# A change to a kernel

A Trainium2 kernel in Tile for eight cores. Each change is traced through the code before it is run; then its result is given, and at the end why.

## The inputs

From the reference program:

~~~python
kernel_name = 'mk_seq_postln_d1_jaxref_r8_38e36b'
~~~

The reference program's inputs, by name, type and shape, before any split over the cores:

~~~text
L0_attn_x: bfloat16 [32, 256, 128]
L0_attn_in_proj_w: bfloat16 [512, 128]
L0_attn_in_proj_b: bfloat16 [512]
L0_attn_conv_w: bfloat16 [256, 1, 4]
L0_attn_conv_b: bfloat16 [256]
L0_attn_A_log: bfloat16 [256, 16]
L0_attn_B_param: bfloat16 [256, 16]
L0_attn_C_param: bfloat16 [256, 16]
L0_attn_log_dt: bfloat16 [256]
L0_attn_out_proj_w: bfloat16 [128, 256]
L0_attn_out_proj_b: bfloat16 [128]
L0_ffn_shared_w1: bfloat16 [256, 128]
L0_ffn_shared_w2: bfloat16 [128, 256]
L0_ffn_expert_w1: bfloat16 [8, 256, 128]
L0_ffn_expert_w2: bfloat16 [8, 128, 256]
L0_ffn_router_w: bfloat16 [8, 128]
L0_ffn_ln_gamma: bfloat16 [128]
L0_ffn_ln_beta: bfloat16 [128]
~~~

## The kernel

This version passes the check below.

~~~python
import concourse.bass as bass
from concourse import mybir
from concourse.libnrt import PhysicalAddress, get_dma_mask_from_physical, logical_to_physical_core_id
from concourse.masks import make_identity
BF = mybir.dt.bfloat16
F32 = mybir.dt.float32
ALU = mybir.AluOpType
ACTF = mybir.ActivationFunctionType
AX = mybir.AxisListType.X
PSUM = bass.MemoryType.PSUM
SHARD = ("core_a", "core_b", "hbm")
EPS = 1e-5
def input_shard_spec():
    return {
        "L0_attn_x": (SHARD, None, None),
        "L0_attn_A_log": (SHARD, None),
        "L0_attn_B_param": (SHARD, None),
        "L0_attn_C_param": (SHARD, None),
        "L0_attn_log_dt": (SHARD,),
        "L0_ffn_expert_w1": (SHARD, None, None),
        "L0_ffn_expert_w2": (SHARD, None, None),
    }
def kernel(tc, ins, outs):
    nc = tc.nc
    with (
        tc.sbuf_pool(name="cst", bufs=1) as cp,
        tc.sbuf_pool(name="wk", bufs=2) as wk,
        tc.tile_pool(name="psz", bufs=3, space=PSUM) as psz,
        tc.tile_pool(name="psa", bufs=2, space=PSUM) as psa,
        tc.tile_pool(name="psm", bufs=2, space=PSUM) as psm,
        tc.manual_schedule(),
        nc.allow_non_contiguous_dma(reason="small parameter vectors, toeplitz reads"),
    ):
        _body(tc, nc, ins, outs[0], cp, wk, psz, psa, psm)
def _body(tc, nc, ins, out, cp, wk, psz, psa, psm):
    A = {k.replace("L0_attn_", "").replace("L0_ffn_", ""): v for k, v in ins.items()}
    def sb(shape, dt, name):
        return cp.tile(shape, dt, name=name)
    EWall = sb([128, 8, 4, 128], BF, "EWall")
    U = [sb([128, 1024], BF, f"U{c}") for c in range(2)]
    Yr = [sb([128, 4, 256], BF, f"Yr{i}") for i in range(2)]
    OUTg = [sb([128, 8, 2, 128], BF, f"OUTg{b}") for b in range(4)]
    kpar = sb([4, 4, 128], BF, "kpar")
    ldt = sb([4, 8], BF, "ldt")
    xs = sb([128, 4, 2, 128], BF, "xs")
    wx = sb([128, 2, 2, 128], BF, "wx")
    cw = sb([128, 2, 4], BF, "cw")
    cb = sb([128, 2], BF, "cb")
    ib = sb([128, 2], BF, "ib")
    ibr = sb([128, 8], BF, "ibr")
    gb = sb([128, 2], BF, "gb")
    wq = sb([128, 2, 4, 128], BF, "wq")
    opw = sb([128, 256], BF, "opw")
    rw = sb([8, 128], BF, "rw")
    bo = sb([128, 1], BF, "bo")
    ipw = A["in_proj_w"]
    warm = sb([128, 512], BF, "warm")
    ident = sb([128, 128], BF, "ident")
    tau = sb([128, 64], F32, "tau")
    xT = sb([128, 4, 259], BF, "xT")
    ones1 = sb([1, 1], BF, "ones1")
    kmask = sb([128, 4, 2], F32, "kmask")
    hm2 = sb([128, 2], F32, "hm2")
    tri = sb([128, 64], BF, "tri")
    onesm = sb([128, 128], BF, "onesm")
    mhalf = sb([128, 8], F32, "mhalf")
    e1c = sb([128, 1], F32, "e1c")
    vidx = sb([128, 4, 8], F32, "vidx")
    chunks = [(0, 2), (2, 1), (3, 1)]
    hc = sb([128, 8, 128], BF, "hc")
    gbf = sb([128, 2], F32, "gbf")
    mv = sb([128, 8], F32, "mv")
    s = sb([128, 8], F32, "s")
    s1 = sb([128, 8], F32, "s1")
    C = [dict() for _ in chunks]
    H = [dict(), dict()]
    ph, phw = {}, {}
    def evac(b, eng):
        (nc.scalar.copy if eng == "act" else nc.vector.tensor_copy)(
            hc[:, 2 * b:2 * b + 2].rearrange("p t d -> p (t d)"), prv[b][:])
    def stats_act(b):
        for t in range(2):
            sq = wk.tile([128, 128], BF, name="sqa", tag="sqa")
            nc.scalar.activation(sq[:], prv[b][:, 128 * t:128 * t + 128], ACTF.Square, scale=128 ** -0.5,
                                 accum_out=mv[:, 2 * b + t:2 * b + t + 1])
    E1 = EPS * EPS / (1 + EPS)
    def stats(b):
        for t in range(2):
            sq = wk.tile([128, 128], BF, name="sq", tag="sq")
            p = hc[:, 2 * b + t, :]
            nc.vector.tensor_tensor_reduce(sq[:], p, p, 1.0 / 128, 0.0, ALU.mult, ALU.add, mv[:, 2 * b + t:2 * b + t + 1])
    def spow(b, nb):
        r = slice(2 * b, 2 * b + 2 * nb)
        nc.gpsimd.tensor_scalar(s[:, r], mv[:, r], E1, None, ALU.add)
        nc.gpsimd.tensor_tensor(s[:, r], s[:, r], mhalf[:, 0:2 * nb], ALU.pow)
    def s1pow():
        nc.gpsimd.tensor_scalar(s1[:], mv[:], EPS, None, ALU.add)
        nc.gpsimd.tensor_tensor(s1[:], s1[:], mhalf[:], ALU.pow)
    dgs = {}
    def ln1_dg(b):
        for t in (2 * b, 2 * b + 1):
            dgs[t] = wk.tile([128, 128], BF, name="dg", tag="dg", bufs=8)
            nc.vector.tensor_scalar(dgs[t][:], ident[:], s[:, t:t + 1], None, ALU.mult)
    def ln1_mm(b):
        if b == 1:
            t_ = [psm.tile([128, 128], F32, name="ph", tag="m"), psa.tile([128, 128], F32, name="ph", tag="r", bufs=2)]
            ph[b] = [x[:] for x in t_]
        else:
            t_ = psm.tile([128, 2, 128], F32, name="ph", tag="m")
            ph[b] = [t_[:, 0, :], t_[:, 1, :]]
            phw[b] = t_[:].rearrange("p t k -> p (t k)")
        for i in range(2):
            nc.tensor.matmul(ph[b][i], hc[:, 2 * b + i, :], dgs[2 * b + i][:], start=True, stop=True)
    hT = [sb([128, 512], BF, f"hT{h}") for h in range(2)]
    def ln1_hT(b, eng):
        dst = hT[b // 2][:, 256 * (b % 2):256 * (b % 2) + 256]
        for d, src in [(dst, phw[b])] if b in phw else [(dst[:, 128 * i:128 * i + 128], ph[b][i]) for i in range(2)]:
            if eng == "act":
                nc.scalar.activation(d, src, ACTF.Identity, bias=gbf[:, 1:2], scale=gbf[:, 0:1])
            else:
                nc.vector.tensor_scalar(d, src, gbf[:, 0:1], gbf[:, 1:2], ALU.mult, ALU.add)
    def logits(h):
        d = H[h]
        d["pl"] = psm.tile([128, 4, 8], F32, name="pl", tag="m")
        for t in range(4):
            nc.tensor.matmul(d["pl"][:, t, :], hT[h][:, t * 128:(t + 1) * 128], rwT[:], start=True, stop=True)
    def route_a(h):
        d = H[h]
        lm = sb([128, 4], F32, f"lm{h}")
        nc.vector.tensor_reduce(lm[:], d["pl"][:], AX, ALU.max)
        nc.vector.tensor_tensor(dl[:, 4 * h:4 * h + 4], d["pl"][:], lm[:].unsqueeze(2).broadcast_to([128, 4, 8]), ALU.subtract)
    def route_b(h):
        d = H[h]
        vv = sb([128, 4, 8], F32, f"vv{h}")
        d["v"] = sb([128, 4], BF, f"v{h}")
        nc.vector.scalar_tensor_tensor(vv[:], dl[:, 4 * h:4 * h + 4], 0.0, vidx[:], ALU.is_ge, ALU.mult)
        nc.vector.tensor_reduce(d["v"][:], vv[:], AX, ALU.max)
    def spread_mm(h):
        d = H[h]
        if h == 0:
            d["pv"] = [psa.tile([128, 256], F32, name="pv", tag="r", bufs=2), psz.tile([128, 256], F32, name="pv", tag="z")]
        else:
            d["pv"] = [psm.tile([128, 256], F32, name="pv", tag="m") for _ in range(2)]
        for t in range(4):
            nc.tensor.matmul(d["pv"][t // 2][:, (t % 2) * 128:(t % 2) * 128 + 128],
                             d["v"][:, t:t + 1].broadcast_to([128, 128]), ident[:], start=True, stop=True)
    vb = [sb([128, 512], BF, f"vb{h}") for h in range(2)]
    def spread(h, engs="da"):
        for i in range(2):
            (nc.vector.tensor_copy if engs[i] == "d" else nc.scalar.copy)(vb[h][:, 256 * i:256 * i + 256],
                                                                         H[h]["pv"][i][:])
    gs = sb([128, 8], F32, "gs")
    ge = sb([128, 8], F32, "ge")
    xg = sb([128, 8], F32, "xg")
    dl = sb([128, 8, 8], F32, "dl")
    th = sb([128, 8, 8], F32, "th")
    den = sb([128, 8, 8], F32, "den")
    x1g = sb([128, 8, 128], BF, "x1g")
    sx = sb([128, 8, 128], BF, "sx")
    def gate_a():
        nc.scalar.activation(th[:], dl[:], ACTF.Tanh, scale=-0.5)
        nc.gpsimd.tensor_scalar(den[:], th[:], 1.0, None, ALU.add)
        nc.gpsimd.tensor_scalar(th[:], th[:], -1.0, 1.0, ALU.mult, ALU.add)
    def gate_b():
        nc.vector.reciprocal(den[:], den[:])
        nc.gpsimd.tensor_tensor(th[:], th[:], den[:], ALU.mult)
    def gate_c():
        nc.vector.tensor_reduce(gs[:], th[:], AX, ALU.add)
        nc.gpsimd.tensor_tensor(xg[:], gs[:], s1[:], ALU.mult)
        for t in range(8):
            nc.gpsimd.tensor_scalar(x1g[:, t, :], hc[:, t, :], xg[:, t:t + 1], None, ALU.mult)
            if t == 3:
                nc.gpsimd.tensor_tensor(ge[:], gs[:], gs[:], ALU.mult)
                nc.gpsimd.tensor_scalar(ge[:], ge[:], EPS, None, ALU.mult)
    def mix(h, ts):
        for t in ts:
            nc.vector.scalar_tensor_tensor(sx[:, 4 * h + t, :], H[h]["pS"][:, t, :], gs[:, 4 * h + t:4 * h + t + 1],
                                           x1g[:, 4 * h + t, :], ALU.mult, ALU.add)
    def mix_mm(c):
        b0, nb = chunks[c]
        if c == 2:
            for t in range(2):
                nc.tensor.matmul(C[c]["pRt"][t][:], ident[:], sx[:, 2 * b0 + t, :], start=False, stop=False)
            return
        nc.tensor.matmul(C[c]["pR"][:].rearrange("p t k -> p (t k)"), ident[:],
                         sx[:, 2 * b0:2 * b0 + 2 * nb].rearrange("p t k -> p (t k)"), start=False, stop=False)
    def final_a(c):
        d = C[c]
        b0, nb = chunks[c]
        n = 2 * nb
        st = sb([128, n, 6], F32, f"st{c}")
        ag = sb([128, n, 2], F32, f"ag{c}")
        d["rs"] = sb([128, n], F32, f"rs{c}")
        d["OUT"] = sb([128, n, 128], BF, f"OUT{c}")
        for t in range(n):
            nc.vector.bn_stats(st[:, t, :], d["pR"][:, t, :])
        for t in range(n):
            nc.vector.bn_aggr(ag[:, t, :], st[:, t, :])
        nc.gpsimd.tensor_tensor(d["rs"][:], ag[:, :, 1], ge[:, 2 * b0:2 * b0 + n], ALU.add)
        nc.gpsimd.tensor_tensor(d["rs"][:], d["rs"][:], mhalf[:, 0:n], ALU.pow)
    def final_b(c, t, eng):
        d = C[c]
        if eng == "act":
            nc.scalar.mul(d["OUT"][:, t, :], d["pR"][:, t, :], d["rs"][:, t:t + 1])
        else:
            nc.vector.tensor_scalar(d["OUT"][:, t, :], d["pR"][:, t, :], d["rs"][:, t:t + 1], None, ALU.mult)
    def final_last():
        d = C[2]
        b0 = chunks[2][0]
        st = sb([128, 2, 6], F32, "stl")
        ag = sb([128, 2, 2], F32, "agl")
        sd = sb([128, 2], F32, "sdl")
        d["OUT"] = sb([128, 2, 128], BF, "OUT2")
        for t in range(2):
            nc.vector.bn_stats(st[:, t, :], d["pRt"][t][:])
        for t in range(2):
            nc.vector.bn_aggr(ag[:, t, :], st[:, t, :])
            nc.scalar.activation(sd[:, t:t + 1], ag[:, t, 1:2], ACTF.Sqrt, bias=ge[:, 2 * b0 + t:2 * b0 + t + 1])
        nc.vector.reciprocal(sd[:], sd[:])
        nc.scalar.mul(d["OUT"][:, 0, :], d["pRt"][0][:], sd[:, 0:1])
        nc.vector.tensor_scalar(d["OUT"][:, 1, :], d["pRt"][1][:], sd[:, 1:2], None, ALU.mult)
    ov = out.rearrange("(r b) (p t) d -> b p r (t d)", b=4, t=2)
    def send(c, i):
        b = chunks[c][0] + i
        src = C[c]["OUT"][:, 2 * i:2 * i + 2].rearrange("p t d -> p (t d)")
        got = OUTg[b][:].rearrange("p r t d -> p r (t d)")
        for arm in tc.SwitchCoreId([mybir.EngineType.Pool, mybir.EngineType.SP]):
            rank = arm.logical % 8
            phys = [logical_to_physical_core_id(arm.logical - rank + r, arm.node_id_4) for r in range(8)]
            if rank:
                to = PhysicalAddress.from_phys(phys[0], node_id=arm.node_id_4)
                co.remote_dma(got[:, rank], src, remote_sem=co.sems[b], pid=to.pnc, routing_id=to.rid,
                              dma_engine_mask=get_dma_mask_from_physical(arm.pa.phys, phys[0]))
            else:
                if b == 0:
                    co.wait_entry_barrier(synchronizes=[OUTg[0][:]])
                inc = sum(bin(get_dma_mask_from_physical(phys[r], phys[0])).count("1") for r in range(1, 8))
                nc.sync.dma_start(out=ov[b][:, 0], in_=src)
                co.wait_inc(co.sems[b], inc, acquire=[OUTg[b][:]])
                nc.sync.dma_start(out=ov[b][:, 1:8], in_=got[:, 1:8])
    if True:
        nc.vector.memset(warm[:], 0.0)
        nc.vector.memset(ones1[:], 1.0)
        nc.sync.dma_start(out=xs[:].rearrange("p b t d -> p b (t d)"),
                          in_=A["x"].rearrange("b (p t) d -> p b (t d)", t=2))
        nc.gpsimd.dma_start(out=ldt[:], in_=A["log_dt"].rearrange("(h g r) -> g r h", h=2, g=4))
        def kload(eng, i, name):
            src = A[name].rearrange("(h g r) n -> g r h n", h=2, g=4)
            eng.dma_start(out=kpar[:, i, :].rearrange("g (r h n) -> g r h n", r=4, h=2), in_=src)
        kload(nc.scalar, 0, "A_log")
        nc.scalar.dma_start(out=cw[:].rearrange("p c t -> p (c t)"),
                            in_=A["conv_w"].rearrange("(p c) o t -> p (c o t)", c=2))
        nc.sync.dma_start(out=wx[:, 0].rearrange("p c k -> p (c k)"),
                            in_=ipw[0:256, :].rearrange("(p c) k -> p (c k)", c=2))
        make_identity(nc, ident[:])
        nc.gpsimd.iota(tau[:], [[1, 64]], base=0, channel_multiplier=0, allow_small_or_imprecise_dtypes=True)
        nc.gpsimd.memset(xT[:, :, 0:3], 0.0)
        cctx = tc.collective(replica_groups=[list(range(8))], sems=5,
                             shared_outs=[EWall[:], U[0][:], U[1][:], Yr[0][:], Yr[1][:]])
        with cctx as cc:
            nc.sync.dma_start(out=ib[:], in_=A["in_proj_b"][0:256].rearrange("(p c) -> p c", c=2))
            nc.sync.dma_start(out=cb[:], in_=A["conv_b"].rearrange("(p c) -> p c", c=2))
            kload(nc.sync, 1, "B_param")
            kload(nc.sync, 2, "C_param")
            nc.gpsimd.memset(kmask[:], 1.0)
            nc.gpsimd.affine_select(out=kmask[:], in_=kmask[:], pattern=[[-32, 4], [-16, 2]], base=0,
                                    channel_multiplier=1, compare_op=ALU.is_ge, fill=0.0)
            nc.gpsimd.affine_select(out=kmask[:], in_=kmask[:], pattern=[[32, 4], [16, 2]], base=15,
                                    channel_multiplier=-1, compare_op=ALU.is_ge, fill=0.0)
            nc.vector.tensor_copy(kpar[:, 3, :].rearrange("g (c n) -> g c n", n=16),
                                  ldt[:].unsqueeze(2).broadcast_to([4, 8, 16]))
            opb = sb([128, 8, 4, 32], BF, "opb")
            b2 = sb([128, 8], F32, "b2")
            nc.sync.dma_start(out=wx[:, 1], in_=ipw[256:512, :].rearrange("(c p) k -> p c k", c=2))
            for o, (n1, n2) in enumerate((("expert_w1", "expert_w2"), ("shared_w1", "shared_w2"))):
                w1 = A[n1]
                w2 = A[n2]
                if o == 0:
                    w1 = w1.rearrange("e f d -> (e f) d")
                    w2 = w2.rearrange("e f d -> (e f) d")
                nc.sync.dma_start(out=wq[:, o, 0:2, :], in_=w1.rearrange("(h p) d -> p h d", h=2))
                nc.sync.dma_start(out=wq[:, o, 2:4, :].rearrange("p h d -> p (h d)"), in_=w2[:, :])
                if o == 0:
                    nc.sync.dma_start(out=opw[:], in_=A["out_proj_w"][:, :])
            for b in range(4):
                nc.sync.dma_start(out=ibr[32 * b:32 * b + 32, :],
                                  in_=A["in_proj_b"][256:512].rearrange("(r i j) -> j r i", r=8, i=8))
            nc.sync.dma_start(out=rw[:], in_=A["router_w"][:, :])
            nc.sync.dma_start(out=bo[:], in_=A["out_proj_b"].rearrange("(p o) -> p o", o=1))
            nc.sync.dma_start(out=gb[:, 0:1], in_=A["ln_gamma"].rearrange("(p o) -> p o", o=1))
            nc.sync.dma_start(out=gb[:, 1:2], in_=A["ln_beta"].rearrange("(p o) -> p o", o=1))
            def warmup(n, cols=512):
                pwm = psa.tile([128, 512], F32, name="pwm", tag="r", bufs=2)
                for _ in range(n):
                    nc.tensor.matmul(pwm[:, 0:cols], warm[:, 0:128], warm[:, 0:cols], start=True, stop=True)
            warmup(32, 96)
            kp2 = psm.tile([128, 4, 4], BF, name="kp2", tag="m")
            for i in (0, 3):
                nc.tensor.transpose(kp2[:, i, :], kpar[:, i, :], ident[0:4, 0:4])
            rate = sb([128, 4], F32, "rate")
            edt = sb([128, 4], F32, "edt")
            wgt = sb([128, 4], F32, "wgt")
            idh = ident[:].rearrange("p (r h a) -> p h r a", r=8, h=2)
            idm = sb([128, 2, 64], BF, "idm")
            nc.gpsimd.tensor_copy(idm[:].rearrange("p h (r a) -> p h r a", r=8), idh)
            kps = sb([128, 4, 4], F32, "kps")
            nc.vector.tensor_reduce(hm2[:], kmask[:].rearrange("p r h -> p h r"), AX, ALU.add)
            nc.vector.tensor_copy(kps[:, 0::3, :], kp2[:, 0::3, :])
            nc.vector.tensor_tensor(rate[:], kps[:, 0, :], kps[:, 3, :], ALU.add)
            nc.scalar.activation(rate[:], rate[:], ACTF.Exp)
            nc.scalar.activation(edt[:], kps[:, 3, :], ACTF.Exp)
            kE = sb([128, 4, 256], BF, "kE")
            kF = sb([128, 4, 64], F32, "kF")
            kx = sb([128, 4, 4], F32, "kx")
            nc.gpsimd.tensor_tensor(kF[:], rate[:].unsqueeze(2).broadcast_to([128, 4, 64]),
                                    tau[:].unsqueeze(1).broadcast_to([128, 4, 64]), ALU.mult)
            tdum = sb([1, 1], BF, "tdum")
            cwF = sb([128, 2, 4], F32, "cwF")
            diag = sb([128, 2, 4, 128], BF, "diag")
            nc.vector.tensor_copy(cwF[:], cw[:])
            def diags(ct, ks=range(4)):
                for k in ks:
                    nc.vector.tensor_scalar(diag[:, ct, k], ident[:], cwF[:, ct, k:k + 1], None, ALU.mult)
            diags(0)
            diags(1, (0,))
            cwf = sb([128, 2, 4], F32, "cwf")
            bu = sb([128, 2], F32, "bu")
            pc = sb([128, 2, 3], F32, "pc")
            nc.gpsimd.tensor_tensor(cwf[:], cw[:], ib[:].unsqueeze(2).broadcast_to([128, 2, 4]), ALU.mult)
            nc.gpsimd.tensor_copy(pc[:, :, 2:3], cwf[:, :, 0:1])
            nc.gpsimd.tensor_tensor(pc[:, :, 1:2], cwf[:, :, 0:1], cwf[:, :, 1:2], ALU.add)
            nc.gpsimd.tensor_tensor(pc[:, :, 0:1], pc[:, :, 1:2], cwf[:, :, 2:3], ALU.add)
            nc.gpsimd.tensor_tensor(bu[:], pc[:, :, 0], cwf[:, :, 3], ALU.add)
            nc.gpsimd.tensor_tensor(bu[:], bu[:], cb[:], ALU.add)
            nc.gpsimd.memset(tri[:], 1.0)
            for h in range(2):
                nc.gpsimd.affine_select(out=tri[64 * h:64 * h + 64], in_=tri[64 * h:64 * h + 64], pattern=[[1, 64]],
                                        base=-63, channel_multiplier=1, compare_op=ALU.is_ge, fill=0.0)
            nc.gpsimd.memset(onesm[:], 1.0 / 128)
            nc.gpsimd.memset(mhalf[:], -0.5)
            nc.gpsimd.memset(e1c[:], E1)
            WT = sb([128, 2, 4, 128], BF, "WT")
            W2T = sb([128, 8, 4, 8], BF, "W2T")
            pws = {}
            def wtap(ct):
                pws[ct] = (psm.tile([128, 2, 128], F32, name="pw", tag="m"),
                           psa.tile([128, 2, 128], F32, name="pw", tag="r", bufs=2))
                for i in range(2):
                    nc.tensor.matmul(pws[ct][i][:], wx[:, 0, ct, :], diag[:, ct, 2 * i:2 * i + 2], start=True, stop=True)
            def wcopy(ct, halves=(0, 1)):
                for i in halves:
                    nc.vector.tensor_copy(WT[:, ct, 2 * i:2 * i + 2], pws[ct][i][:])
            pxs = {}
            def xtrans(bp):
                px = pxs[bp] = psz.tile([128, 2, 2, 128], BF, name="px", tag="z")
                for b in range(2):
                    for tt in range(2):
                        nc.tensor.transpose(px[:, b, tt, :], xs[:, 2 * bp + b, tt, :], ident[:])
            def xcopy(bp, eng):
                (nc.scalar.copy if eng == "act" else nc.vector.tensor_copy)(xT[:, 2 * bp:2 * bp + 2, 3:259].rearrange("k b (p t) -> k b p t", t=2),
                                      pxs[bp][:].rearrange("k b t p -> k b p t"))
            xtrans(0)
            warmup(1)
            xcopy(0, "act")
            for j, c in enumerate((64.0, 128.0, 192.0, -63.0)):
                nc.scalar.activation(kx[:, j], rate[:], ACTF.Exp, scale=c)
            nc.scalar.activation(kF[:], kF[:], ACTF.Exp)
            nc.scalar.activation(tdum[:], ones1[:], ACTF.Silu)
            wtap(0)
            xtrans(1)
            kp3 = psa.tile([128, 2, 4], BF, name="kp3", tag="s", bufs=1)
            for i in (1, 2):
                nc.tensor.transpose(kp3[:, i - 1, :], kpar[:, i, :], ident[0:4, 0:4])
            wcopy(0)
            xcopy(1, "dve")
            diags(1, (1,))
            nc.vector.tensor_tensor(wgt[:], edt[:], kp3[:, 0, :], ALU.mult)
            sc = sb([128, 2, 3], F32, "sc")
            hs = sb([128, 2, 3], F32, "hs")
            nhs = sb([128, 2, 3], F32, "nhs")
            EW = sb([128, 2, 4, 128], BF, "EW")
            qa = [sb([128, 4, 128], BF, f"qa{o}") for o in range(2)]
            qb = [sb([128, 4, 128], BF, f"qb{o}") for o in range(2)]
            def quant1(o, js):
                for j in js:
                    lo, hi = ((0, 1), (1, 2), (2, 4))[j]
                    ab = wk.tile([128, 2, 128], BF, name="ab", tag="ab")
                    nc.scalar.activation(ab[:, 0:hi - lo], wq[:, o, lo:hi, :], ACTF.Abs,
                                         accum_out=sc[:, o, j:j + 1])
            def quant1v(o, js):
                if 0 in js:
                    nc.vector.tensor_reduce(sc[:, o, 0:2], wq[:, o, 0:2, :], AX, ALU.add, apply_absolute_value=True)
                else:
                    nc.vector.tensor_reduce(sc[:, o, 2:3], wq[:, o, 2:4, :].rearrange("p h d -> p (h d)"), AX, ALU.add,
                                            apply_absolute_value=True)
            def quant2():
                nc.gpsimd.tensor_scalar(sc[:, :, 0:2], sc[:, :, 0:2], 1.0 / 128, EPS, ALU.mult, ALU.max)
                nc.gpsimd.tensor_scalar(sc[:, :, 2:3], sc[:, :, 2:3], 1.0 / 256, EPS, ALU.mult, ALU.max)
                nc.gpsimd.tensor_scalar(hs[:], sc[:], 0.5, None, ALU.mult)
                nc.gpsimd.tensor_scalar(nhs[:], sc[:], -0.5, None, ALU.mult)
            def quant3(o, j, eng=None):
                lo, hi = ((0, 1), (1, 2), (2, 4))[j]
                for q_, thr, op in ((qa, hs, ALU.is_gt), (qb, nhs, ALU.is_lt)):
                    e = nc.vector if q_ is qa else nc.gpsimd
                    if eng in (None, e):
                        e.tensor_scalar(q_[o][:, lo:hi, :], wq[:, o, lo:hi, :], thr[:, o, j:j + 1], sc[:, o, j:j + 1],
                                        op, ALU.mult)
            cen = sb([128, 128], BF, "cen")
            neg = sb([128, 2, 128], BF, "neg")
            pes = {}
            def quant_mm(o):
                pe = pes[o] = (psa.tile([128, 4, 128], F32, name="pe", tag="r", bufs=2) if o == 0 else
                               psz.tile([128, 4, 128], F32, name="pe", tag="z"))
                for j in range(4):
                    nc.tensor.matmul(pe[:, j, :], qa[o][:, j, :], ident[:] if j < 2 else cen[:], start=True, stop=False)
                    nc.tensor.matmul(pe[:, j, :], qb[o][:, j, :], neg[:, j // 2], start=False, stop=True)
            def quant_ev(o):
                nc.scalar.copy(EW[:, o], pes[o][:])
            u = [sb([128, 4, 256], BF, f"u{c}") for c in range(2)]
            T = [sb([128, 8, 256], BF, f"T{q}") for q in range(2)]
            pTs = {}
            def kmm(q, rgs):
                for rg in rgs:
                    pool, tag = ((psa, "r"), (psm, "m"))[rg // 2]
                    pT = pTs[q, rg] = pool.tile([128, 2, 256], F32, name="pT", tag=tag, bufs=2)
                    for ii in range(2):
                        g = 2 * q + ii
                        nc.tensor.matmul(pT[:, ii, :], klhs[32 * rg:32 * rg + 32, g].rearrange("p h s -> p (h s)"),
                                         kE[32 * rg:32 * rg + 32, g, :], start=True, stop=True, tile_position=(32 * rg, 0))
            def kev(q, rg, eng):
                if eng == "act":
                    nc.scalar.copy(T[q][:, rg::4, :], pTs[q, rg][:])
                else:
                    nc.vector.tensor_copy(T[q][:, rg::4, :], pTs[q, rg][:])
            def kmaskT(q, eng):
                eng.tensor_tensor(T[q][:, :, 0:64], T[q][:, :, 0:64], tri[:].unsqueeze(1).broadcast_to([128, 8, 64]),
                                        ALU.mult)
            def upart(ct, bp, mid=None):
                pu = psz.tile([128, 2, 256], F32, name="pu", tag="z")
                for k in range(4):
                    if k == 2 and mid:
                        mid()
                    nc.tensor.matmul(pu[:], WT[:, ct, k, :], xT[:, bp * 2:bp * 2 + 2, k:k + 256], start=(k == 0),
                                     stop=(k == 3))
                nc.vector.tensor_tensor(pu[:, :, 0:3], pu[:, :, 0:3], pc[:, ct, :].unsqueeze(1).broadcast_to([128, 2, 3]),
                                        ALU.subtract)
                nc.scalar.activation(u[ct][:, bp * 2:bp * 2 + 2, ::-1], pu[:], ACTF.Silu, bias=bu[:, ct:ct + 1])
            def usend(ct):
                return cc.remote_dma_broadcast_einops(
                    U[ct][:], u[ct][:].rearrange("p b t -> p (b t)"),
                    remote_sem=cc.sems[ct], rearrange="R (S a) f -> S (R a) f", sizes={"a": 16})
            klhs = sb([128, 4, 2, 64], BF, "klhs")
            upart(0, 0)
            diags(1, (2, 3))
            def weights1():
                wtap(1)
                nc.vector.tensor_tensor(wgt[:], wgt[:], kp3[:, 1, :], ALU.mult)
                wcopy(1)
            upart(0, 1, weights1)
            nc.gpsimd.tensor_copy(kE[:, :, 0:64], kF[:])
            def kmul(j):
                nc.gpsimd.tensor_tensor(kE[:, :, 64 * j + 64:64 * j + 128], kF[:],
                                        kx[:, j].unsqueeze(2).broadcast_to([128, 4, 64]), ALU.mult)
            kmul(0)
            nc.gpsimd.tensor_tensor(wgt[:], wgt[:], kx[:, 3], ALU.mult)
            wm = sb([128, 4, 2], F32, "wm")
            nc.gpsimd.tensor_tensor(wm[:], wgt[:].unsqueeze(2).broadcast_to([128, 4, 2]),
                                    hm2[:].unsqueeze(1).broadcast_to([128, 4, 2]), ALU.mult)
            kmul(1)
            kmul(2)
            uinc = [usend(0)]
            nc.gpsimd.tensor_tensor(cen[:], ident[:], onesm[:], ALU.subtract)
            nc.gpsimd.tensor_scalar(neg[:, 0], ident[:], -1.0, None, ALU.mult)
            nc.gpsimd.tensor_scalar(neg[:, 1], cen[:], -1.0, None, ALU.mult)
            nc.gpsimd.tensor_copy(b2[:], ibr[:])
            quant1v(1, (0,))
            quant1v(1, (2,))
            upart(1, 0)
            quant1(0, (2,))
            nc.vector.tensor_tensor(klhs[:], kF[:].unsqueeze(2).broadcast_to([128, 4, 2, 64]),
                                    wm[:].unsqueeze(3).broadcast_to([128, 4, 2, 64]), ALU.mult)
            quant1v(0, (0,))
            upart(1, 1)
            uinc.append(usend(1))
            kmm(0, range(4))
            pw2 = psa.tile([128, 2, 128], BF, name="pw2", tag="s", bufs=1)
            for ct in range(2):
                nc.tensor.transpose(pw2[:, ct, :], wx[:, 1, ct, :], ident[:])
            po2 = psz.tile([128, 8], BF, name="po2", tag="z")
            nc.tensor.transpose(po2[:], rw[:], ident[0:8, 0:8])
            kev(0, 0, "dve")
            kev(0, 1, "dve")
            rwT = sb([128, 8], BF, "rwT")
            nc.vector.tensor_copy(rwT[:], po2[:])
            kev(0, 2, "act")
            kev(0, 3, "act")
            nc.gpsimd.iota(vidx[:], [[0, 4], [-1, 8]], base=8, channel_multiplier=0, allow_small_or_imprecise_dtypes=True)
            nc.gpsimd.tensor_copy(gbf[:], gb[:])
            nc.gpsimd.tensor_scalar(gbf[:, 0:1], gbf[:, 0:1], (1.0 + EPS) ** -0.5, None, ALU.mult)
            nc.gpsimd.tensor_copy(opb[:, :, 0].rearrange("o i (j r) -> o i j r", j=4),
                                  opw[:].rearrange("o (r i j) -> o i j r", r=8, i=8))
            kmaskT(0, nc.gpsimd)
            nc.gpsimd.tensor_copy(opb[:, :, 1], opb[:, :, 0])
            nc.gpsimd.tensor_copy(opb[:, :, 2:4], opb[:, :, 0:2])
            gate2 = [sb([128, 2, 2, 256], BF, f"gate2{i}") for i in range(2)]
            pgs = {}
            def gates_mm(q, h, pool, tag):
                pg = pgs[q, h] = pool.tile([128, 2, 256], F32, name="pg", tag=tag)
                for ii in range(2):
                    i = 4 * h + 2 * q + ii
                    for b in range(4):
                        nc.tensor.matmul(pg[32 * b:32 * b + 32, ii, :], W2T[:, i].rearrange("k j r -> k (j r)"),
                                         xT[:, b, 3:259], start=True, stop=True, tile_position=(0, 32 * b))
            def gates_act(q, h):
                for ii in range(2):
                    i = 4 * h + 2 * q + ii
                    nc.scalar.activation(gate2[q][:, h, ii], pgs[q, h][:, ii], ACTF.Silu, bias=b2[:, i:i + 1])
            def gates(q, h, pool, tag):
                gates_mm(q, h, pool, tag)
                gates_act(q, h)
            def quant23():
                for j in range(3):
                    quant3(1, j, nc.gpsimd)
                nc.gpsimd.tensor_scalar(qa[1][:, 2:4, :], wq[:, 1, 2:4, :], hs[:, 1, 2:3], sc[:, 1, 2:3], ALU.is_gt,
                                        ALU.mult)
            UT = [sb([128, 4, 8, 4, 8], BF, f"UT{c}") for c in range(2)]
            def utrans(ct, kk):
                pt = psz.tile([128, 2, 4, 64], F32, name="pt", tag="z")
                for k2 in range(2):
                    k = 2 * kk + k2
                    for b in range(4):
                        s0 = b * 256 + (3 - k) * 64
                        for h in range(2):
                            nc.tensor.matmul(pt[64 * h:64 * h + 64, k2, b, :], U[ct][:, s0:s0 + 64], idm[:, h],
                                             start=True, stop=True, tile_position=(0, 64 * h))
                dst = UT[ct][:, 2 * kk:2 * kk + 2].rearrange("s k a b r -> s k b r a")
                src = pt[:].rearrange("s k b (r a) -> s k b r a", r=8)
                for k2 in range(2):
                    if kk == 0:
                        nc.vector.tensor_copy(dst[:, k2], src[:, k2])
                    else:
                        nc.scalar.copy(dst[:, k2], src[:, k2])
            opT = sb([128, 8, 128], BF, "opT")
            def opw_t(h):
                po = psa.tile([128, 4, 128], F32, name="po", tag="r", bufs=2)
                for i in range(4):
                    nc.tensor.matmul(po[:, i, :], opb[:, 4 * h + i].rearrange("o b c -> o (b c)"), cen[:], start=True,
                                     stop=True)
                nc.vector.tensor_copy(opT[:, 4 * h:4 * h + 4], po[:])
            Ys = [sb([128, 2, 2, 256], BF, f"Ys{i}") for i in range(2)]
            yinc = []
            pY = {}
            def conv(q):
                for h in range(2):
                    if (q, h) not in pY:
                        if (q, h) == (0, 1):
                            pY[q, h] = psa.tile([128, 2, 256], F32, name="pY", tag="s", bufs=1)
                        else:
                            pY[q, h] = psz.tile([128, 2, 256], F32, name="pY", tag="z")
                for ii in range(2):
                    for k in range(4):
                        for j in range(4):
                            for h in range(2):
                                ap = 2 * (2 * q + ii) + j // 2
                                nc.tensor.matmul(
                                    pY[q, h][32 * j:32 * j + 32, ii, 64 * k:256],
                                    UT[j % 2][64 * h:64 * h + 64, k, ap].rearrange("s b r -> s (b r)"),
                                    T[q][64 * h:64 * h + 64, 4 * ii + j, 0:256 - 64 * k],
                                    start=(k == 0), stop=(k == 3), tile_position=(64 * h, 32 * j))
            def ysend(q):
                nc.vector.tensor_copy(Ys[q][:, 0], pY[q, 0][:])
                nc.scalar.copy(Ys[q][:, 1], pY[q, 1][:])
                yinc.append(cc.remote_dma_broadcast_einops(
                    Yr[q][:].rearrange("p i t -> p (i t)"), Ys[q][:].rearrange("p h i t -> p (h i t)"),
                    remote_sem=cc.sems[2 + q], rearrange="R (j b S) f -> S (b j R) f", sizes={"j": 4, "b": 4}))
            cc.wait_inc(cc.sems[0], uinc[0], acquire=[U[0][:]])
            utrans(0, 0)
            utrans(0, 1)
            nc.scalar.copy(W2T[:].rearrange("k i j r -> k r i j"),
                           pw2[:].rearrange("k c (r i j) -> k (c r) i j", r=4, i=8))
            kmm(1, range(4))
            kev(1, 0, "dve")
            kev(1, 2, "act")
            kev(1, 3, "act")
            cc.wait_inc(cc.sems[1], uinc[1], acquire=[U[1][:]])
            utrans(1, 0)
            utrans(1, 1)
            kev(1, 1, "dve")
            kmaskT(1, nc.vector)
            gates(0, 0, psm, "m")
            quant2()
            conv(0)
            gates_mm(0, 1, psm, "m")
            quant3(0, 0, nc.gpsimd)
            ysend(0)
            gates_act(0, 1)
            for j in range(2):
                quant3(0, j, nc.vector)
            quant3(0, 1, nc.gpsimd)
            conv(1)
            ysend(1)
            quant3(0, 2, nc.gpsimd)
            quant23()
            gates(1, 0, psm, "m")
            quant3(0, 2, nc.vector)
            opw_t(0)
            gates(1, 1, psm, "m")
            opw_t(1)
            prv = [psz.tile([128, 256], F32, name="pr", tag="z") for b in range(3)]
            prv.append(psa.tile([128, 256], F32, name="pr3", tag="s", bufs=1))
            def pr_init(b):
                nc.tensor.matmul(prv[b][:].rearrange("p (t k) -> p t k", t=2), bo[:].broadcast_to([128, 128]),
                                 cen[:].unsqueeze(1).broadcast_to([128, 2, 128]), start=True, stop=False)
                for tt in range(2):
                    nc.tensor.matmul(prv[b][:, tt * 128:tt * 128 + 128], xT[:, b, 3 + tt::2], cen[:], start=False,
                                     stop=False)
            quant_mm(0)
            quant_ev(0)
            einc = cc.remote_dma_broadcast_einops(
                EWall[:].rearrange("p r j k -> p r (j k)"), EW[:, 0].rearrange("p j k -> p (j k)"),
                remote_sem=cc.sems[4], repeat="R p f -> S p R f")
            for b in range(4):
                pr_init(b)
            nc.scalar.activation(tdum[:], ones1[:], ACTF.Sqrt)
            for q in range(2):
                cc.wait_inc(cc.sems[2 + q], yinc[q], acquire=[Yr[q][:]])
                g = wk.tile([128, 4, 256], BF, name="g", tag="g")
                nc.vector.tensor_tensor(g[:], Yr[q][:], gate2[q][:].rearrange("p h i t -> p (h i) t"), ALU.mult)
                if q == 0:
                    pass
                else:
                    quant3(1, 0, nc.vector)
                    quant3(1, 1, nc.vector)
                for h in range(2):
                    for ii in range(2):
                        for tt in range(2):
                            for b in range(4):
                                nc.tensor.matmul(prv[b][:, tt * 128:tt * 128 + 128], g[32 * b:32 * b + 32, 2 * h + ii, tt::2],
                                                 opT[32 * b:32 * b + 32, 4 * h + 2 * q + ii, :], start=False,
                                                 stop=(q == 1 and h == 1 and ii == 1 and tt == 1), tile_position=(32 * b, 0))
            def root(h):
                r = slice(4 * h, 4 * h + 4)
                nc.scalar.activation(s[:, r], mv[:, r], ACTF.Sqrt, bias=e1c[:])
                if h == 0:
                    nc.vector.reciprocal(s[:, r], s[:, r])
            evac(0, "dve")
            stats_act(1)
            stats(0)
            evac(1, "act")
            evac(2, "dve")
            root(0)
            evac(3, "act")
            warmup(4)
            quant_mm(1)
            stats_act(3)
            ln1_dg(0)
            ln1_mm(0)
            ln1_dg(1)
            ln1_mm(1)
            quant_ev(1)
            ln1_hT(0, "act")
            stats(2)
            ln1_hT(1, "dve")
            root(1)
            nc.scalar.activation(tdum[:], ones1[:], ACTF.Silu)
            logits(0)
            route_a(0)
            nc.vector.reciprocal(s[:, 4:8], s[:, 4:8])
            ln1_dg(2)
            route_b(0)
            ln1_dg(3)
            s1pow()
            cc.wait_inc(cc.sems[4], einc, acquire=[EWall[:]])
    with tc.collective(replica_groups=[list(range(8))], sems=4, shared_outs=[o[:] for o in OUTg]) as co:
        steps = [(0, 8), (3, 8)] + [(0, e) for e in range(8)]
        steps += [(c, e) for c in (1, 2) for e in range(8)]
        SBC = 1
        hm = {}
        Ms = {}
        PM = (6, 7)
        def mask(i):
            if i <= 15 and i not in Ms:
                h, e = divmod(i, 8)
                eng, tag = (nc.gpsimd, f"Mp{i}") if i in PM else (nc.vector, "M")
                Ms[i] = wk.tile([128, 512], BF, name="M", tag=tag, bufs=1 if i in PM else 3)
                eng.tensor_scalar(Ms[i][:], vb[h][:], float(8 - e), None, ALU.is_equal)
        def masked(i):
            if i <= 15:
                h, e = divmod(i, 8)
                hm[i] = wk.tile([128, 512], BF, name="hm", tag="hm", bufs=4)
                nc.vector.tensor_tensor(hm[i][:], hT[h][:], Ms[i][:], ALU.mult)
        M2 = {}
        order2 = [(c, e) for c in (1, 2) for e in range(8)]
        def half(n):
            for m in range(n, min(n + 2, 16)):
                if m not in M2:
                    c, e = order2[m]
                    M2[m] = wk.tile([128, 256], BF, name="M2", tag="M2", bufs=3)
                    nc.vector.tensor_scalar(M2[m][:], vb[1][:, 256 * (c - 1):256 * c], float(8 - e), None, ALU.is_equal)
            c, e = order2[n]
            hm[c, e] = wk.tile([128, 256], BF, name="hm2", tag="hm2", bufs=8)
            nc.vector.tensor_tensor(hm[c, e][:], hT[1][:, 256 * (c - 1):256 * c], M2[n][:], ALU.mult)
        se_ = {}
        def w1(k, mid=None):
            c, e = steps[k]
            W = EW[:, 1] if e == 8 else EWall[:, e]
            if e == 8:
                rhs = hT[0 if c == 0 else 1][:]
            elif c == 0:
                rhs = hm[e][:]
            else:
                rhs = hm[c, e][:]
            N = rhs.shape[1]
            se = se_[k] = wk.tile([128, 2, N], BF, name="se", tag=f"se{N}", bufs=4 if N == 512 else 6)
            if N == 256:
                pz = psz.tile([128, 2, N], F32, name="pz", tag="z")
                for f in range(2):
                    nc.tensor.matmul(pz[:, f, :], W[:, f, :], rhs, start=True, stop=True)
                nc.scalar.activation(se[:], pz[:], ACTF.Silu)
            else:
                pz = [psz.tile([128, N], F32, name="pz", tag="z") for f in range(2)]
                for f in range(2):
                    nc.tensor.matmul(pz[f][:], W[:, f, :], rhs, start=True, stop=True)
                for f in range(2):
                    nc.scalar.activation(se[:, f, :], pz[f][:], ACTF.Silu)
                    if f == 0 and mid:
                        mid()
        def w2(k, ts=None):
            c, e = steps[k]
            W = EW[:, 1] if e == 8 else EWall[:, e]
            se = se_[k]
            n = se[:].shape[2] // 128
            if e == 8:
                acc = H[0 if c == 0 else 1]["pS"] = psa.tile([128, n, 128], F32, name="pS", tag="s", bufs=1)
            else:
                if e == 0:
                    if c == 2:
                        C[c]["pRt"] = [psa.tile([128, 128], F32, name="pR", tag="r", bufs=2),
                                       psa.tile([128, 128], F32, name="pRs", tag="s", bufs=1)]
                    else:
                        C[c]["pR"] = psa.tile([128, n, 128], F32, name="pR", tag="r", bufs=2)
                acc = C[c].get("pR")
            for t in range(n) if ts is None else ts:
                for f in range(2):
                    split = c == 2 and e < 8
                    nc.tensor.matmul(C[c]["pRt"][t][:] if split else acc[:, t, :], se[:, f, t * 128:(t + 1) * 128],
                                     W[:, 2 + f, :], start=(e in (0, 8) and (split or t == 0) and f == 0),
                                     stop=(e >= 7 and (split or t == n - 1) and f == 1))
        M_, X = (lambda i: (lambda: mask(i))), (lambda i: (lambda: masked(i)))
        Hf = lambda *ns: (lambda: [half(n) for n in ns])
        fill = {
            2: [lambda: logits(1), X(2), lambda: route_a(1), M_(3)],
            3: [lambda: route_b(1), X(3), lambda: spread_mm(1), M_(4), X(4), lambda: spread(1, "dd"), gate_a],
            4: [M_(5), X(5), gate_b],
            5: [X(6), gate_c],
            6: [X(7), Hf(0, 1)],
            7: [lambda: mix(0, (0, 1)), Hf(2, 3)],
            8: [lambda: mix(0, (2, 3)), Hf(4)],
            9: [lambda: mix_mm(0), lambda: w2(SBC), Hf(5, 6)],
            10: [Hf(7)],
            11: [lambda: final_a(0), lambda: mix(1, (0, 1))],
            12: [Hf(8), lambda: mix(1, (2, 3)), Hf(9)],
            13: [lambda: final_b(0, 0, "dve"), lambda: final_b(0, 1, "dve"), lambda: send(0, 0)],
            14: [lambda: final_b(0, 2, "dve"), lambda: final_b(0, 3, "dve"), lambda: send(0, 1), Hf(10)],
            15: [Hf(11)],
            16: [lambda: mix_mm(1), Hf(12)],
            17: [Hf(13)],
            18: [Hf(14)],
            19: [Hf(15)],
            21: [lambda: final_a(1)],
            22: [lambda: mix_mm(2)],
            23: [lambda: final_b(1, 0, "dve"), lambda: final_b(1, 1, "dve"), lambda: send(1, 0)],
        }
        def early():
            ln1_mm(2)
            ln1_mm(3)
            ln1_hT(2, "dve")
            ln1_hT(3, "act")
            spread_mm(0)
            spread(0, "da")
        w1(0, early)
        mask(0)
        masked(0)
        mask(1)
        masked(1)
        mask(2)
        mask(6)
        mask(7)
        w1(1)
        w1(2)
        w2(0)
        for k in range(2, len(steps) - 1):
            if k > 2:
                w1(k)
                if k < 11:
                    for j in (k - 1,):
                        if j != SBC:
                            w2(j)
                elif k > 12:
                    w2(k - 3)
            for f in fill.get(k, ()):
                f()
        k = len(steps) - 1
        w1(k)
        nc.scalar.activation(tdum[:], ones1[:], ACTF.Sqrt)
        w2(k - 3)
        for t in range(2):
            for j in (k - 2, k - 1):
                w2(j, (t,))
        w2(k, (0,))
        w2(k, (1,))
        final_last()
        send(2, 0)
~~~

## The check

Each version is built for the chip and then run in the instruction-level simulator with its race detector on. The run must end, and the outputs must be finite and agree with the reference within bounds. A version can fail by a data race, a semaphore race, a deadlock, NaN or inf, wrong values, a read of memory that it has not written, or a refusal by the build. The simulator fills memory that was never written with NaN and refuses most reads of bytes that still belong to an earlier tile. Tile gives a tile its slot at its first write; tiles of one tag take their slots in the order in which the code first writes them, while other ready work may be reordered; a deadlock over slots is found when the kernel is built.

## Change 1, to the kernel above

~~~diff
--- before.py
+++ after.py
@@ -87,7 +87,7 @@
     def stats(b):
         for t in range(2):
             sq = wk.tile([128, 128], BF, name="sq", tag="sq")
-            p = hc[:, 2 * b + t, :]
+            p = prv[b][:, 128 * t:128 * t + 128]
             nc.vector.tensor_tensor_reduce(sq[:], p, p, 1.0 / 128, 0.0, ALU.mult, ALU.add, mv[:, 2 * b + t:2 * b + t + 1])
     def spow(b, nb):
         r = slice(2 * b, 2 * b + 2 * nb)
@@ -97,8 +97,8 @@
         nc.gpsimd.tensor_scalar(s1[:], mv[:], EPS, None, ALU.add)
         nc.gpsimd.tensor_tensor(s1[:], s1[:], mhalf[:], ALU.pow)
     dgs = {}
-    def ln1_dg(b):
-        for t in (2 * b, 2 * b + 1):
+    def ln1_dg(b, ts=None):
+        for t in ts or (2 * b, 2 * b + 1):
             dgs[t] = wk.tile([128, 128], BF, name="dg", tag="dg", bufs=8)
             nc.vector.tensor_scalar(dgs[t][:], ident[:], s[:, t:t + 1], None, ALU.mult)
     def ln1_mm(b):
@@ -124,16 +124,20 @@
         d["pl"] = psm.tile([128, 4, 8], F32, name="pl", tag="m")
         for t in range(4):
             nc.tensor.matmul(d["pl"][:, t, :], hT[h][:, t * 128:(t + 1) * 128], rwT[:], start=True, stop=True)
-    def route_a(h):
+    def route_a(h, mid=None):
         d = H[h]
         lm = sb([128, 4], F32, f"lm{h}")
         nc.vector.tensor_reduce(lm[:], d["pl"][:], AX, ALU.max)
+        if mid:
+            mid()
         nc.vector.tensor_tensor(dl[:, 4 * h:4 * h + 4], d["pl"][:], lm[:].unsqueeze(2).broadcast_to([128, 4, 8]), ALU.subtract)
-    def route_b(h):
+    def route_b(h, mid=None):
         d = H[h]
         vv = sb([128, 4, 8], F32, f"vv{h}")
         d["v"] = sb([128, 4], BF, f"v{h}")
         nc.vector.scalar_tensor_tensor(vv[:], dl[:, 4 * h:4 * h + 4], 0.0, vidx[:], ALU.is_ge, ALU.mult)
+        if mid:
+            mid()
         nc.vector.tensor_reduce(d["v"][:], vv[:], AX, ALU.max)
     def spread_mm(h):
         d = H[h]
@@ -495,11 +499,10 @@
             kev(0, 2, "act")
             kev(0, 3, "act")
             nc.gpsimd.iota(vidx[:], [[0, 4], [-1, 8]], base=8, channel_multiplier=0, allow_small_or_imprecise_dtypes=True)
-            nc.gpsimd.tensor_copy(gbf[:], gb[:])
-            nc.gpsimd.tensor_scalar(gbf[:, 0:1], gbf[:, 0:1], (1.0 + EPS) ** -0.5, None, ALU.mult)
+            quant2()
+            kmaskT(0, nc.gpsimd)
             nc.gpsimd.tensor_copy(opb[:, :, 0].rearrange("o i (j r) -> o i j r", j=4),
                                   opw[:].rearrange("o (r i j) -> o i j r", r=8, i=8))
-            kmaskT(0, nc.gpsimd)
             nc.gpsimd.tensor_copy(opb[:, :, 1], opb[:, :, 0])
             nc.gpsimd.tensor_copy(opb[:, :, 2:4], opb[:, :, 0:2])
             gate2 = [sb([128, 2, 2, 256], BF, f"gate2{i}") for i in range(2)]
@@ -521,8 +524,6 @@
             def quant23():
                 for j in range(3):
                     quant3(1, j, nc.gpsimd)
-                nc.gpsimd.tensor_scalar(qa[1][:, 2:4, :], wq[:, 1, 2:4, :], hs[:, 1, 2:3], sc[:, 1, 2:3], ALU.is_gt,
-                                        ALU.mult)
             UT = [sb([128, 4, 8, 4, 8], BF, f"UT{c}") for c in range(2)]
             def utrans(ct, kk):
                 pt = psz.tile([128, 2, 4, 64], F32, name="pt", tag="z")
@@ -588,7 +589,6 @@
             kev(1, 1, "dve")
             kmaskT(1, nc.vector)
             gates(0, 0, psm, "m")
-            quant2()
             conv(0)
             gates_mm(0, 1, psm, "m")
             quant3(0, 0, nc.gpsimd)
@@ -601,6 +601,8 @@
             ysend(1)
             quant3(0, 2, nc.gpsimd)
             quant23()
+            nc.gpsimd.tensor_copy(gbf[:], gb[:])
+            nc.gpsimd.tensor_scalar(gbf[:, 0:1], gbf[:, 0:1], (1.0 + EPS) ** -0.5, None, ALU.mult)
             gates(1, 0, psm, "m")
             quant3(0, 2, nc.vector)
             opw_t(0)
@@ -614,23 +616,25 @@
                 for tt in range(2):
                     nc.tensor.matmul(prv[b][:, tt * 128:tt * 128 + 128], xT[:, b, 3 + tt::2], cen[:], start=False,
                                      stop=False)
+            for b in range(4):
+                pr_init(b)
             quant_mm(0)
             quant_ev(0)
             einc = cc.remote_dma_broadcast_einops(
                 EWall[:].rearrange("p r j k -> p r (j k)"), EW[:, 0].rearrange("p j k -> p (j k)"),
                 remote_sem=cc.sems[4], repeat="R p f -> S p R f")
-            for b in range(4):
-                pr_init(b)
             nc.scalar.activation(tdum[:], ones1[:], ACTF.Sqrt)
             for q in range(2):
                 cc.wait_inc(cc.sems[2 + q], yinc[q], acquire=[Yr[q][:]])
                 g = wk.tile([128, 4, 256], BF, name="g", tag="g")
-                nc.vector.tensor_tensor(g[:], Yr[q][:], gate2[q][:].rearrange("p h i t -> p (h i) t"), ALU.mult)
+                for h in range(2):
+                    nc.vector.tensor_tensor(g[:, 2 * h:2 * h + 2], Yr[q][:, 2 * h:2 * h + 2], gate2[q][:, h], ALU.mult)
                 if q == 0:
                     pass
                 else:
                     quant3(1, 0, nc.vector)
                     quant3(1, 1, nc.vector)
+                    quant3(1, 2, nc.vector)
                 for h in range(2):
                     for ii in range(2):
                         for tt in range(2):
@@ -641,40 +645,38 @@
             def root(h):
                 r = slice(4 * h, 4 * h + 4)
                 nc.scalar.activation(s[:, r], mv[:, r], ACTF.Sqrt, bias=e1c[:])
-                if h == 0:
-                    nc.vector.reciprocal(s[:, r], s[:, r])
-            evac(0, "dve")
-            stats_act(1)
             stats(0)
             evac(1, "act")
-            evac(2, "dve")
+            evac(0, "act")
+            stats(1)
             root(0)
+            stats(2)
             evac(3, "act")
+            evac(2, "act")
             warmup(4)
             quant_mm(1)
-            stats_act(3)
+            nc.vector.reciprocal(s[:, 0:4], s[:, 0:4])
             ln1_dg(0)
             ln1_mm(0)
             ln1_dg(1)
             ln1_mm(1)
             quant_ev(1)
+            stats(3)
             ln1_hT(0, "act")
-            stats(2)
             ln1_hT(1, "dve")
             root(1)
             nc.scalar.activation(tdum[:], ones1[:], ACTF.Silu)
             logits(0)
-            route_a(0)
-            nc.vector.reciprocal(s[:, 4:8], s[:, 4:8])
-            ln1_dg(2)
-            route_b(0)
+            route_a(0, lambda: nc.vector.reciprocal(s[:, 4:8], s[:, 4:8]))
+            ln1_dg(2, (4,))
+            route_b(0, lambda: ln1_dg(2, (5,)))
             ln1_dg(3)
             s1pow()
             cc.wait_inc(cc.sems[4], einc, acquire=[EWall[:]])
     with tc.collective(replica_groups=[list(range(8))], sems=4, shared_outs=[o[:] for o in OUTg]) as co:
-        steps = [(0, 8), (3, 8)] + [(0, e) for e in range(8)]
+        steps = [(0, 8), (0, 0), (3, 8)] + [(0, e) for e in range(1, 8)]
         steps += [(c, e) for c in (1, 2) for e in range(8)]
-        SBC = 1
+        SBC = 2
         hm = {}
         Ms = {}
         PM = (6, 7)
@@ -771,31 +773,31 @@
             22: [lambda: mix_mm(2)],
             23: [lambda: final_b(1, 0, "dve"), lambda: final_b(1, 1, "dve"), lambda: send(1, 0)],
         }
-        def early():
-            ln1_mm(2)
-            ln1_mm(3)
-            ln1_hT(2, "dve")
-            ln1_hT(3, "act")
-            spread_mm(0)
-            spread(0, "da")
-        w1(0, early)
-        mask(0)
-        masked(0)
+        w1(0)
+        ln1_mm(2)
+        spread_mm(0)
+        ln1_mm(3)
+        hm[0] = wk.tile([128, 512], BF, name="hm", tag="hm", bufs=4)
+        for i in range(2):
+            r = slice(256 * i, 256 * i + 256)
+            nc.vector.scalar_tensor_tensor(hm[0][:, r], H[0]["pv"][i][:], 8.0, hT[0][:, r], ALU.is_equal, ALU.mult)
+            j = 1 - i
+            nc.scalar.copy(vb[0][:, 256 * j:256 * j + 256], H[0]["pv"][j][:])
+        ln1_hT(2, "dve")
+        ln1_hT(3, "act")
+        w2(0)
+        w1(1)
         mask(1)
         masked(1)
         mask(2)
         mask(6)
         mask(7)
-        w1(1)
         w1(2)
-        w2(0)
         for k in range(2, len(steps) - 1):
             if k > 2:
                 w1(k)
                 if k < 11:
-                    for j in (k - 1,):
-                        if j != SBC:
-                            w2(j)
+                    w2(1 if k - 1 == SBC else k - 1)
                 elif k > 12:
                     w2(k - 3)
             for f in fill.get(k, ()):
~~~

### Trace

1. The hunks in order.
- `stats`: operand `p` moves from `hc` (SBUF) to `prv[b]` (PSUM).
- `ln1_dg` gains `ts`; `route_a` and `route_b` gain `mid`.
- The `gbf` pair moves later; `quant2()` and `kmaskT(0)` move earlier.
- `quant23` loses a gpsimd write of `qa[1][:, 2:4]`; a `quant3(1, 2, nc.vector)` appears in the q=1 trip.
- `pr_init` moves ahead of `quant_mm(0)` (tags z, s against r).
- The `g` multiply splits by h.
- Evacuations go to ACT, all four statistics to `stats`; the reciprocals of `s` move.
- `steps` puts (0,0) at index 1 and (3,8) at index 2; `SBC = 2`.
- `early` is unrolled after `w1(0)`; `hm[0]` is computed from `pv`; the `w2` schedule changes.

2. Does `quant2` now read `sc` before it is written? Its columns come from `quant1v(1, (0,))`, `quant1v(1, (2,))`, `quant1(0, (2,))` and `quant1v(0, (0,))`: [1,0:2], [1,2], [0,2], [0,0:2]. All six are written earlier in the code, before `kmm(0, range(4))`. The gpsimd operands are SBUF only. `gbf` is first read in `ln1_hT(0, "act")`, after its new place. `kmaskT(0)` still follows all four `kev(0, ...)`. This closes.

3. Who writes `qa[1][:, 2:4]`? With `eng` the vector engine, `quant3(1, 2, nc.vector)` takes the `qa` arm, lo=2, hi=4, threshold `hs[:, 1, 2:3]`: the same bytes and formula as the removed line. It precedes `quant_mm(1)`. The `qb` half comes from `quant23`. The split of `g` covers rows 0:2 and 2:4, each against `gate2[q][:, h]` of [128, 2, 256], so the matmul reads are written.

4. Can moving `pr_init` block slots? The three z tiles need `pY[0,0]`, `pY[1,0]`, `pY[1,1]` freed, and the s tile needs `pY[0,1]`; both `ysend` calls come earlier. `quant_mm(0)` takes an r slot after `opw_t`, whose vector copies depend on nothing later. No cycle.

5. Statistics order on each queue. DVE: stats 0, 1, 2, reciprocal, dg 0 to 3, stats 3, `ln1_hT(1)`. ACT: evac 1, evac 0, `root(0)`, evac 3, evac 2, `quant_ev(1)`, `ln1_hT(0)`, `root(1)`. `root(0)` needs mv 0 to 3, from stats 0 and 1; `root(1)` needs stats 2 and 3. `quant_mm(1)` needs a z slot, freed by stats 0 and evac 0. Does ACT collide with DVE on a bank? Both read `prv[b]`, but these are tracked accesses of one tile and are ordered. No hang or race here.

6. Are the operands of the new `stats` legal for VectorE? The lines are `p = prv[b][:, 128 * t:128 * t + 128]` and `nc.vector.tensor_tensor_reduce(sq[:], p, p, 1.0 / 128, ...)`. `prv` comes from `psz` and `psa`, both PSUM. Both tensor inputs are therefore PSUM. The Trainium skill's PSUM page says that a VectorE instruction may take at most one tensor input from PSUM, and that a second is read as zeros with no error. The exceptions it names (pointer scalars and the match-value pairs) do not cover this one. The old text read `hc`, bf16 in SBUF, twice; `stats_act` covered the PSUM case with a one-input Square on ScalarE.

7. Following that value for b=0, t=0: the product is p times 0, the sum is 0, and `mv[:, 0]` becomes 0 instead of the variance. All eight columns now come this way, since no `stats_act` call remains. `root` gives sqrt(0 + E1) with E1 about 1e-10, so 1e-5, and the reciprocal is 1e5. `dgs` then scales `hc` by 1e5 instead of by the inverse deviation. `hT` is finite but enormous, the tanh in `gate_a` saturates, and `s1` becomes 1e-5 to the power -0.5, about 316. bf16 holds 1e5, so nothing forces NaN; the error is in the values.

8. Second half, slots. Tag m runs ph0, ph1a, pl0, ph2, ph3; `ph3` waits for `pl0`, read by `route_a(0)`, already queued. Tag z: `w1(0)` takes two and `pv[1]` the third; `w1(1)` waits for the two Silus. Tag r: `pv[0]`, then `pR` at `w2(1)`. Tag s: `pS` at `w2(0)` follows `prv[3]`, read by evac 3 and stats 3. No cycle.

9. Does the held `se` of SBC=2 starve the 512 tag with four slots? At k=3 se0 is already used, `w1(3)` writes and `w2(1)` releases se1. From k=4 on, `w2(k - 1)` frees one per trip while se2 stays until `w2(SBC)` at k=9. At most se2, the previous and the current tile are live: three of four. It closes.

10. `hm[0]`: the scalar_tensor_tensor reads `pv[i]` (one PSUM input) and `hT[0]` (SBUF), compares with 8.0, the value `mask(0)` used. `pv` is v passed through an identity, integers 1 to 8, exact. `vb[0]` is written whole by the two ACT copies before `mask(1)`. `Ms[0]` is no longer read. Indices 3 to 9 still hold e=1 to 7, so every `X(e)` precedes its `w1(e + 2)`. `pR` starts in `w2(1)`, before `w2(3)` and `mix_mm(0)`.

11. Weighing: scheduling, slots and routing all close. The one fault is the pair of PSUM inputs in `stats`. By the stated rule it acts on every schedule, silently, and spoils the variance of every token. What remains uncertain is whether the simulator reproduces the zero read or the builder refuses the pair. The forecast is finite, wrong values.

Verdict before the run: it gives wrong values (chance of passing: 42 in 100).

### Result

The version was refused by the build.

~~~text
AssertionError: custom_op TENSOR_TENSOR_REDUCE: in0 and in1 are both PSUM; copy one to SBUF first
~~~

## Trying a fix

Step 6 found this fault: "in0 and in1 are both PSUM" names the two `p` operands of `tensor_tensor_reduce` in `stats`. A repair can supply statistics straight from `prv[b]` with one PSUM input; `bn_stats` does, as in `final_a`, while `hc` would need earlier evacuation.

~~~diff
--- before.py
+++ after.py
@@ -70,5 +70,5 @@
     hc = sb([128, 8, 128], BF, "hc")
     gbf = sb([128, 2], F32, "gbf")
-    mv = sb([128, 8], F32, "mv")
+    mv = sb([128, 8, 2], F32, "mv")
     s = sb([128, 8], F32, "s")
     s1 = sb([128, 8], F32, "s1")
@@ -83,17 +83,17 @@
             sq = wk.tile([128, 128], BF, name="sqa", tag="sqa")
             nc.scalar.activation(sq[:], prv[b][:, 128 * t:128 * t + 128], ACTF.Square, scale=128 ** -0.5,
-                                 accum_out=mv[:, 2 * b + t:2 * b + t + 1])
+                                 accum_out=mv[:, 2 * b + t, 1:2])
     E1 = EPS * EPS / (1 + EPS)
     def stats(b):
         for t in range(2):
-            sq = wk.tile([128, 128], BF, name="sq", tag="sq")
-            p = prv[b][:, 128 * t:128 * t + 128]
-            nc.vector.tensor_tensor_reduce(sq[:], p, p, 1.0 / 128, 0.0, ALU.mult, ALU.add, mv[:, 2 * b + t:2 * b + t + 1])
+            bst = wk.tile([128, 6], F32, name="bst", tag="bst")
+            nc.vector.bn_stats(bst[:], prv[b][:, 128 * t:128 * t + 128])
+            nc.vector.bn_aggr(mv[:, 2 * b + t, :], bst[:])
     def spow(b, nb):
         r = slice(2 * b, 2 * b + 2 * nb)
-        nc.gpsimd.tensor_scalar(s[:, r], mv[:, r], E1, None, ALU.add)
+        nc.gpsimd.tensor_scalar(s[:, r], mv[:, r, 1], E1, None, ALU.add)
         nc.gpsimd.tensor_tensor(s[:, r], s[:, r], mhalf[:, 0:2 * nb], ALU.pow)
     def s1pow():
-        nc.gpsimd.tensor_scalar(s1[:], mv[:], EPS, None, ALU.add)
+        nc.gpsimd.tensor_scalar(s1[:], mv[:, :, 1], EPS, None, ALU.add)
         nc.gpsimd.tensor_tensor(s1[:], s1[:], mhalf[:], ALU.pow)
     dgs = {}
@@ -645,5 +645,5 @@
             def root(h):
                 r = slice(4 * h, 4 * h + 4)
-                nc.scalar.activation(s[:, r], mv[:, r], ACTF.Sqrt, bias=e1c[:])
+                nc.scalar.activation(s[:, r], mv[:, r, 1], ACTF.Sqrt, bias=e1c[:])
             stats(0)
             evac(1, "act")
~~~

Each `bn_stats` now has one PSUM input, and `bn_aggr` reads SBUF and puts the variance in column 1 of `mv`, which every reader takes. The variance equals the mean square only where the mean is zero; the `cen` products leave a mean of rounding size, so values should hold. The tag `bst` has two small slots, used in order on VectorE. A second fault hidden by the build refusal remains the larger risk, though steps 8 to 10 hold. Chance of passing: 84 in 100.

The patched version passed the check.

The run confirms that the patched version builds and that its outputs stay within bounds; it was not run on a chip. The patch cures the fault for the check, adds no wait on an evacuation, and keeps the statistics on VectorE reading `prv[b]`. It gives up the exact mean square: `mv[:, :, 1]` holds the variance, which leaves out the squared mean. The edits to `stats_act` and `spow` are untested, since nothing calls them.

## Why change 1 failed

The deciding rule is the build's own assertion: this instruction may not take both tensor inputs from PSUM. The Trainium skill's PSUM page states the matching limit for VectorE, at most one tensor input from PSUM. Before the change, `p = hc[:, 2 * b + t, :]` lay in SBUF, and blocks 1 and 3 went through `stats_act`, a ScalarE Square with one tensor input.

On a chip. The build refuses this version, so no program exists and nothing reaches a chip.

The trace in hindsight. Step 6 found the right line and the right rule. Step 7 went wrong: "the product is p times 0" assumes that the pair builds and reads zeros as on the chip. Step 11 named a build refusal as the alternative, yet the forecast was wrong values; its claim that the fault acts silently does not hold for this build, which asserts.

The printed code settles that both operands are PSUM, and the check counts "a refusal by the build" as a failure. An operand pair that is static at trace time and breaks a stated hardware rule can be refused before any value exists. That this particular builder asserts on it is shown only by the message.

Step 7's numbers (1e5, about 316) describe a run that never happened. Steps 8 to 10 named no further fault. The refusal left that half of the change unrun in the failing version; the patched version ran it and passed.

To carry over. When a change moves an operand of a two-input VectorE instruction from SBUF to PSUM, check where both tensor inputs lie, the same slice passed twice included. If both are PSUM, outside the exceptions named in step 6 (pointer scalars and the match-value pairs), forecast a failure, and for `tensor_tensor_reduce` the build's refusal, rather than following the values.
